# Clock-warming filler matmuls redistributed over the steps of both recurrent loops, and a separate semaphore for clearing the cell state

A Trainium2 kernel in raw Bass, reviewed for correctness before it was run.

## The reference

~~~python
import numpy as np
import jax
import jax.numpy as jnp
def _softmax(x, axis=-1):
    return jax.nn.softmax(x, axis=axis)
def _gelu(x):
    return jax.nn.gelu(x, approximate=True)
def _silu(x):
    return jax.nn.silu(x)
def _sigmoid(x):
    return jax.nn.sigmoid(x)
def _layernorm(x, axis=-1, eps=1e-05):
    m = jnp.mean(x, axis=axis, keepdims=True)
    v = jnp.var(x, axis=axis, keepdims=True)
    return (x - m) / jnp.sqrt(v + eps)
def _scatter_add(tgt, idx, src, axis=0):
    return tgt.at[idx].add(src)
def _segment_sum(src, seg, n):
    return jax.ops.segment_sum(src, seg, n)
kernel_name = 'mk_adaln_attn_ffn_d1_seqx_r8_466056'
def setup_inputs(seed: int=0):
    np.random.seed(seed)
    _w = jnp.asarray
    def _rec_inputs():
        import jax
        import jax.numpy as jnp
        _rk = jax.random.key(seed)
        x = -0.0003929 + 0.9999 * jax.random.normal(jax.random.fold_in(_rk, 1), (16, 128, 128), jnp.float32)
        _lenS = 128 - jax.random.randint(jax.random.fold_in(_rk, 7), (16,), 0, max(1, 128 // 4) + 1, jnp.int32)
        _lenS2 = 128 - jax.random.randint(jax.random.fold_in(_rk, 8), (16,), 0, max(1, 128 // 4) + 1, jnp.int32)
        cond_1024 = 0.00513981 + 1.0024 * jax.random.normal(jax.random.fold_in(_rk, 11), (16, 128), jnp.float32)
        return (x, cond_1024)
    x, cond_1024 = _rec_inputs()
    def _L0_cond_setup():
        import jax, jax.numpy as jnp
        import numpy as np
        D = 128
        H = 128
        key = jax.random.key(seed)
        k1, k2, k3, k4 = jax.random.split(key, 4)
        x = jax.random.normal(k1, (32, 64, D), dtype=jnp.float32)
        h0 = jax.random.normal(k2, (32, H), dtype=jnp.float32)
        Wx = jax.random.normal(k3, (D, 4 * H), dtype=jnp.float32) / jnp.sqrt(float(D))
        Wh = jax.random.normal(k4, (H, 4 * H), dtype=jnp.float32) / jnp.sqrt(float(H))
        b = jnp.zeros((4 * H,), dtype=jnp.float32)
        return {'x': x, 'h0': h0, 'Wx': Wx, 'Wh': Wh, 'b': b}
    _L0_cond_all = _L0_cond_setup()
    _L0_cond_in = {k: v for k, v in _L0_cond_all.items() if k in ('Wx', 'Wh', 'b')}
    del _L0_cond_all
    def _L0_attn_setup():
        import jax, jax.numpy as jnp
        import numpy as np
        import math
        IN_DIM = 128
        LATENT_DIM = 32
        OUT_DIM = 128
        def _kaiming(key, fan_out, fan_in):
            std = math.sqrt(2.0 / fan_in)
            return jax.random.normal(key, (fan_out, fan_in), dtype=jnp.float32) * std
        key = jax.random.key(seed)
        kx, kt, kp, kg = jax.random.split(key, 4)
        x = jax.random.normal(kx, (8, 512, IN_DIM), dtype=jnp.float32)
        W_theta = _kaiming(kt, LATENT_DIM, IN_DIM)
        W_phi = _kaiming(kp, LATENT_DIM, IN_DIM)
        W_g = _kaiming(kg, OUT_DIM, IN_DIM)
        return {'x': x, 'W_theta': W_theta, 'W_phi': W_phi, 'W_g': W_g}
    _L0_attn_all = _L0_attn_setup()
    _L0_attn_in = {k: v for k, v in _L0_attn_all.items() if k in ('W_theta', 'W_phi', 'W_g')}
    del _L0_attn_all
    def _L0_cond2_setup():
        import jax, jax.numpy as jnp
        import numpy as np
        import math
        N, T, D, H = (64, 64, 128, 128)
        key = jax.random.key(seed)
        k1, k2, k3, k4 = jax.random.split(key, 4)
        x = jax.random.normal(k1, (N, T, D), dtype=jnp.float32)
        h0 = jax.random.normal(k2, (N, H), dtype=jnp.float32)
        Wx = jax.random.normal(k3, (D, 4 * H), dtype=jnp.float32) / math.sqrt(D)
        Wh = jax.random.normal(k4, (H, 4 * H), dtype=jnp.float32) / math.sqrt(H)
        b = jnp.zeros((4 * H,), dtype=jnp.float32)
        return {'x': x, 'h0': h0, 'Wx': Wx, 'Wh': Wh, 'b': b}
    _L0_cond2_all = _L0_cond2_setup()
    _L0_cond2_in = {k: v for k, v in _L0_cond2_all.items() if k in ('Wx', 'Wh', 'b')}
    del _L0_cond2_all
    def _L0_ffn_setup():
        import jax, jax.numpy as jnp
        import numpy as np
        HIDDEN = 128
        INTER = 512
        key = jax.random.key(seed)
        k1, k2, k3, k4, k5 = jax.random.split(key, 5)
        hidden_states = jax.random.normal(k1, (4, 256, HIDDEN), dtype=jnp.float32)
        W1 = jax.random.normal(k2, (HIDDEN, INTER), dtype=jnp.float32) * (1.0 / np.sqrt(HIDDEN))
        b1 = jax.random.normal(k3, (INTER,), dtype=jnp.float32) * 0.02
        W2 = jax.random.normal(k4, (INTER, HIDDEN), dtype=jnp.float32) * (1.0 / np.sqrt(INTER))
        b2 = jax.random.normal(k5, (HIDDEN,), dtype=jnp.float32) * 0.02
        return {'hidden_states': hidden_states, 'W1': W1, 'b1': b1, 'W2': W2, 'b2': b2}
    _L0_ffn_all = _L0_ffn_setup()
    _L0_ffn_in = {k: v for k, v in _L0_ffn_all.items() if k in ('W1', 'b1', 'W2', 'b2')}
    del _L0_ffn_all
    return {'x': x, 'cond_1024': cond_1024, 'L0_cond_Wx': _L0_cond_in['Wx'], 'L0_cond_Wh': _L0_cond_in['Wh'], 'L0_cond_b': _L0_cond_in['b'], 'L0_attn_W_theta': _L0_attn_in['W_theta'], 'L0_attn_W_phi': _L0_attn_in['W_phi'], 'L0_attn_W_g': _L0_attn_in['W_g'], 'L0_cond2_Wx': _L0_cond2_in['Wx'], 'L0_cond2_Wh': _L0_cond2_in['Wh'], 'L0_cond2_b': _L0_cond2_in['b'], 'L0_ffn_W1': _L0_ffn_in['W1'], 'L0_ffn_b1': _L0_ffn_in['b1'], 'L0_ffn_W2': _L0_ffn_in['W2'], 'L0_ffn_b2': _L0_ffn_in['b2']}
def reference(x, cond_1024, L0_cond_Wx, L0_cond_Wh, L0_cond_b, L0_attn_W_theta, L0_attn_W_phi, L0_attn_W_g, L0_cond2_Wx, L0_cond2_Wh, L0_cond2_b, L0_ffn_W1, L0_ffn_b1, L0_ffn_W2, L0_ffn_b2):
    import jax
    import jax.numpy as jnp
    def _L0_cond_ref(x, h0, Wx, Wh, b):
        import jax, jax.numpy as jnp
        import numpy as np
        D = 128
        H = 128
        Hdim = h0.shape[1]
        x_proj = jnp.einsum('ntd,df->ntf', x, Wx) + b
        def step(carry, xp_t):
            prev_h, prev_c = carry
            h_bar = xp_t + prev_h @ Wh
            i = jax.nn.sigmoid(h_bar[:, 0:Hdim])
            f = jax.nn.sigmoid(h_bar[:, Hdim:2 * Hdim])
            o = jax.nn.sigmoid(h_bar[:, 2 * Hdim:3 * Hdim])
            g = jnp.tanh(h_bar[:, 3 * Hdim:4 * Hdim])
            next_c = f * prev_c + i * g
            next_h = o * jnp.tanh(next_c)
            return ((next_h, next_c), next_h)
        c0 = jnp.zeros_like(h0)
        xs = jnp.swapaxes(x_proj, 0, 1)
        _, hs = jax.lax.scan(step, (h0, c0), xs)
        return jnp.swapaxes(hs, 0, 1)
    def _L0_attn_ref(x, W_theta, W_phi, W_g):
        import jax, jax.numpy as jnp
        import numpy as np
        import math
        IN_DIM = 128
        LATENT_DIM = 32
        OUT_DIM = 128
        def _kaiming(key, fan_out, fan_in):
            std = math.sqrt(2.0 / fan_in)
            return jax.random.normal(key, (fan_out, fan_in), dtype=jnp.float32) * std
        theta_x = jnp.einsum('bnf,lf->bnl', x, W_theta)
        phi_x = jnp.einsum('bnf,lf->bnl', x, W_phi)
        fun_g_x = jnp.einsum('bnf,of->bno', x, W_g)
        scale = 1.0 / math.sqrt(IN_DIM)
        att = jnp.einsum('bnl,bml->bnm', theta_x, phi_x) * scale
        return jnp.einsum('bnm,bmo->bno', att, fun_g_x)
    def _L0_cond2_ref(x, h0, Wx, Wh, b):
        import jax, jax.numpy as jnp
        import numpy as np
        import math
        N, T, D, H = (64, 64, 128, 128)
        Hdim = h0.shape[1]
        c0 = jnp.zeros_like(h0)
        xW = jnp.einsum('ntd,dk->tnk', x, Wx) + b
        def step(carry, xw_t):
            prev_h, prev_c = carry
            a = xw_t + prev_h @ Wh
            i = jax.nn.sigmoid(a[:, :Hdim])
            f = jax.nn.sigmoid(a[:, Hdim:2 * Hdim])
            o = jax.nn.sigmoid(a[:, 2 * Hdim:3 * Hdim])
            g = jnp.tanh(a[:, 3 * Hdim:])
            next_c = f * prev_c + i * g
            next_h = o * jnp.tanh(next_c)
            return ((next_h, next_c), next_h)
        _, hs = jax.lax.scan(step, (h0, c0), xW)
        return jnp.transpose(hs, (1, 0, 2))
    def _L0_ffn_ref(hidden_states, W1, b1, W2, b2):
        import jax, jax.numpy as jnp
        import numpy as np
        HIDDEN = 128
        INTER = 512
        h = jax.nn.relu(jnp.einsum('bsh,hi->bsi', hidden_states, W1) + b1)
        return jnp.einsum('bsi,ih->bsh', h, W2) + b2
    x = x + _L0_attn_ref(_L0_cond_ref(x, cond_1024, L0_cond_Wx, L0_cond_Wh, L0_cond_b), L0_attn_W_theta, L0_attn_W_phi, L0_attn_W_g)
    x = x + _L0_ffn_ref(_L0_cond2_ref(x, cond_1024, L0_cond2_Wx, L0_cond2_Wh, L0_cond2_b), L0_ffn_W1, L0_ffn_b1, L0_ffn_W2, L0_ffn_b2)
    return x
_drawn_inputs = setup_inputs
def setup_inputs(seed=0):
    import zlib
    import numpy as np
    out = dict(_drawn_inputs(seed))
    spreads = {'L0_cond_b': (0.0, 0.1), 'L0_cond2_b': (0.0, 0.294)}
    factors = {'L0_ffn_b1': 4.233, 'L0_ffn_b2': 2.885}
    for name, (base, spread) in spreads.items():
        noise = np.random.default_rng([zlib.crc32(name.encode()), seed]).standard_normal(out[name].shape)
        drawn = base * np.exp(spread * noise) if base else spread * noise
        out[name] = jnp.asarray(drawn.astype(out[name].dtype))
    for name, factor in factors.items():
        out[name] = (out[name] * factor).astype(out[name].dtype)
    return out
~~~

## The kernel before

This version passed the check below.

~~~python
import math
from contextlib import ExitStack
import concourse.bass as bass
from concourse import mybir
def build(nc, x, cond, l1_wx, l1_wh, l1_b, w_theta, w_phi, w_g,
          l2_wx, l2_wh, l2_b, f_w1, f_b1, f_w2, f_b2, out):
    f32 = mybir.dt.float32
    bf16 = mybir.dt.bfloat16
    f16 = mybir.dt.float16
    ALU = mybir.AluOpType
    ACT = mybir.ActivationFunctionType
    NB, T, D = x.shape
    H = D
    LAT = w_theta.shape[0]
    P = 128
    CH = P // NB
    NCH = T // CH
    ITER = NCH // 2
    STEPS = 2 * CH
    NJ = f_w1.shape[1] // P
    WARM1 = [0, 0, 0, 0, 1, 3, 1, 3]
    WARM2 = [1, 1, 0, 1, 1, 1, 1, 1]
    GI, GF, GO, GG = range(4)
    GATES = [GF, GG, GI, GO]
    GINNER = [GG, GI]
    H_UNIT = 2.0 ** 15
    SC_OUT = 1.0 / math.sqrt(D)
    ctx = ExitStack()
    with ctx:
        def sb(name, shape, dt=f32):
            return ctx.enter_context(nc.sbuf_tensor(name, shape, dt))
        def ps(name):
            return ctx.enter_context(nc.psum_tensor(name, [P, 512], f32))
        def sem(name):
            return ctx.enter_context(nc.semaphore(name))
        x_rows = sb("x_rows", [P, 2, D])
        xT = sb("xT", [P, NCH + 1, P])
        x2T = sb("x2T", [P, NCH + 1, P])
        xin = sb("xin", [P, 2, P])
        xres = sb("xres", [P, 2, P])
        ident = sb("ident", [P, P])
        wx = [sb(f"wx{n}", [P, 4 * H]) for n in (1, 2)]
        wh = [sb(f"wh{n}", [P, 4 * H]) for n in (1, 2)]
        bias = [sb(f"bias{n}", [P, 4]) for n in (1, 2)]
        cond_rows = sb("cond_rows", [NB, H])
        h0 = sb("h0", [P, NB])
        wh_parts = [sb(f"wh_parts{n}", [P, 3, 4 * H], bf16) for n in (1, 2)]
        wh_rest = [sb(f"wh_rest{n}", [P, 4 * H]) for n in (1, 2)]
        whf = [sb(f"whf{n}", [P, H]) for n in (1, 2)]
        wtp = sb("wtp", [P, 2, D])
        wg_rows = sb("wg_rows", [P, D])
        proj = sb("proj", [P, 2, D])
        w1 = sb("w1", [P, NJ * P])
        w2 = sb("w2", [P, NJ, D])
        b1 = sb("b1", [P, NJ])
        b2 = sb("b2", [P, D])
        fgate = sb("fgate", [P, NB])
        ogate = sb("ogate", [P, NB])
        scan = sb("scan", [P, 98])
        h_hi = sb("h_hi", [P, STEPS, NB], f16)
        h_lo = sb("h_lo", [P, STEPS, NB], f16)
        warm = sb("warm", [P, 1])
        warm_w = sb("warm_w", [P, P], bf16)
        warm_x = sb("warm_x", [P, 512], bf16)
        zeros = sb("zeros", [P, 2 * P], bf16)
        ring = sb("ring", [P, STEPS, NB])
        hist = sb("hist", [P, NCH, P])
        rows = sb("rows", [P, 2, 2 * D])
        rows_t = sb("rows_t", [P, NB, 2 * D])
        rows0 = sb("rows0", [P, D])
        proj_at = sb("proj_at", [P, D])
        queries = sb("queries", [P, 2 * P])
        batch_of = sb("batch_of", [NB, P])
        same_batch = sb("same_batch", [P, 2 * P])
        scores = sb("scores", [P, 2 * P])
        p_batch = sb("p_batch", [P, NB, D])
        relu = sb("relu", [P, NJ, P])
        y_sb = sb("y_sb", [P, 2, D])
        gibank = [ps("gibank0"), ps("gibank1")]
        fobank = [ps("fobank0"), ps("fobank1")]
        cell = ps("cell")
        bankU, bankV, bankY = ps("bankU"), ps("bankV"), ps("bankY")
        c_scan, tanhc = cell[:, 0:3 * NB], cell[:, 3 * NB:4 * NB]
        c_psum = c_scan.rearrange("p (b k) -> p b k", k=3)[:, :, 2]
        scan_mul, scan_add = scan[:, 0:3 * NB], scan[:, 3 * NB + 1:6 * NB + 1]
        gi_slots = scan[:, 2:6 * NB + 2].rearrange("p (g b k) -> p g b k", g=2, k=3)[:, :, :, 0]
        fc_slots = scan_add.rearrange("p (b k) -> p b k", k=3)[:, :, 2]
        ident_ready = sem("ident_ready")
        weights2_loaded = sem("weights2_loaded")
        cond_loaded = sem("cond_loaded")
        rows_loaded = [sem("rows_loaded0"), sem("rows_loaded1")]
        x_transposed = sem("x_transposed")
        xT_kept = sem("xT_kept")
        cond_transposed = sem("cond_transposed")
        wtp_cleared = sem("wtp_cleared")
        attn_w_loaded = sem("attn_w_loaded")
        proj_ready = sem("proj_ready")
        consts_ready = sem("consts_ready")
        scan_set = sem("scan_set")
        wx_ready = sem("wx_ready")
        wh_ready = sem("wh_ready")
        bias_ready = sem("bias_ready")
        gate_banks_opened = sem("gate_banks_opened")
        seeded = [sem("seeded1"), sem("seeded2")]
        wx1_loaded = sem("wx1_loaded")
        wh1_loaded = sem("wh1_loaded")
        bias1_loaded = sem("bias1_loaded")
        set2_ready = sem("set2_ready")
        h0_kept = sem("h0_kept")
        rows_kept = sem("rows_kept")
        f_ready = [sem("f_ready1"), sem("f_ready2")]
        gi_ready = [sem("gi_ready1"), sem("gi_ready2")]
        o_ready = [sem("o_ready1"), sem("o_ready2")]
        f_done = [sem("f_done1"), sem("f_done2")]
        gi_done = [sem("gi_done1"), sem("gi_done2")]
        tanh_done = [sem("tanh_done1"), sem("tanh_done2")]
        fc_done = [sem("fc_done1"), sem("fc_done2")]
        c_ready = [sem("c_ready1"), sem("c_ready2")]
        h_ready = [sem("h_ready1"), sem("h_ready2")]
        hi_ready = [sem("hi_ready1"), sem("hi_ready2")]
        lo_ready = [sem("lo_ready1"), sem("lo_ready2")]
        parts_ready = [sem("parts_ready1"), sem("parts_ready2")]
        hist_done = sem("hist_done")
        rows_ready = sem("rows_ready")
        rows_moved = [sem("rows_moved0"), sem("rows_moved1")]
        outer_ready = sem("outer_ready")
        p_kept = sem("p_kept")
        late_attn_ready = sem("late_attn_ready")
        batch_ready = sem("batch_ready")
        queries_ready = sem("queries_ready")
        queries_kept = sem("queries_kept")
        scores_ready = sem("scores_ready")
        scores_kept = sem("scores_kept")
        rows0_ready = sem("rows0_ready")
        rows0_kept = sem("rows0_kept")
        early_attn_ready = sem("early_attn_ready")
        x2_first = sem("x2_first")
        x2_done = sem("x2_done")
        xin_loaded = [sem("xin_loaded0"), sem("xin_loaded1")]
        xres_loaded = [sem("xres_loaded0"), sem("xres_loaded1")]
        x2_projected = sem("x2_projected")
        hidden_ready = sem("hidden_ready")
        relu_done = sem("relu_done")
        relu_act_done = sem("relu_act_done")
        y_ready = sem("y_ready")
        y_copied = sem("y_copied")
        y_stored = [sem("y_stored0"), sem("y_stored1")]
        block = ctx.enter_context(nc.Block())
        def gate_cols(g):
            return slice(g * H, (g + 1) * H)
        x_ctb = x.rearrange("b (c t) d -> c t b d", t=CH)
        out_tb = out.rearrange("b (c t) d -> c t b d", t=CH)
        def split_wh(eng, e, layer):
            done, w, parts, rest = parts_ready[layer], wh[layer], wh_parts[layer], wh_rest[layer]
            e.tensor_scalar(whf[layer][:], w[:, gate_cols(GF)], 1.0 / H_UNIT, None, ALU.mult).then_inc(done, 1)
            e.tensor_scalar(parts[:, 0, :], w[:], 1.0 / H_UNIT, None, ALU.mult).then_inc(done, 1)
            eng.wait_ge(done, 2)
            if layer == 0:
                e.scalar_tensor_tensor(out=rest[:], in0=w[:], scalar=1.0 / H_UNIT, in1=parts[:, 0, :],
                                       op0=ALU.mult, op1=ALU.subtract).then_inc(done, 1)
            else:
                e.tensor_scalar(rest[:], w[:], 1.0 / H_UNIT, None, ALU.mult).then_inc(done, 1)
                eng.wait_ge(done, 3)
                e.tensor_tensor(out=rest[:], in0=rest[:], in1=parts[:, 0, :], op=ALU.subtract).then_inc(done, 1)
            eng.wait_ge(done, 3 + layer)
            e.tensor_copy(parts[:, 1, :], rest[:]).then_inc(done, 1)
            eng.wait_ge(done, 4 + layer)
            e.tensor_tensor(out=parts[:, 2, :], in0=rest[:], in1=parts[:, 1, :], op=ALU.subtract).then_inc(done, 1)
        def start_h(layer):
            nc.vector.memset(h_hi[:, STEPS - 1, :], 0.0).then_inc(hi_ready[layer], 1)
            nc.vector.memset(h_lo[:, STEPS - 1, :], 0.0).then_inc(lo_ready[layer], 1)
            nc.vector.memset(c_psum, 0.0).then_inc(fc_done[layer], 1)
        def load_bias(eng, layer, b, done):
            eng.dma_start(bias[layer][:, 1:4], b[0:3 * H].rearrange("(g p) -> p g", p=P),
                          allow_slow_non_contiguous=True).then_inc(done, 16)
            eng.dma_start(bias[layer][:, 0:1], b[3 * H:4 * H].unsqueeze(1),
                          allow_slow_non_contiguous=True).then_inc(done, 16)
        @block.sync
        def _(sp):
            sp.dma_start(x_rows[:, 0, :], x_ctb[0]).then_inc(rows_loaded[0], 16)
            load_bias(sp, 0, l1_b, bias1_loaded)
            sp.dma_start(cond_rows[:], cond).then_inc(cond_loaded, 16)
            sp.dma_start(x_rows[:, 1, :], x_ctb[1]).then_inc(rows_loaded[1], 16)
            sp.sem_inc(rows_moved[0], 32)
            sp.sem_inc(rows_moved[1], 16)
            def move_rows(c, slot):
                sp.wait_ge(rows_kept, c + 3)
                sp.dma_start(rows_t[c * CH:(c + 1) * CH, :, :], rows[:, slot, :]).then_inc(rows_moved[slot], 16)
            for c in range(NCH):
                if c < NCH - 1:
                    sp.wait_ge(x_transposed, c + 1)
                    sp.dma_start(x_rows[:, c % 2, :], x_ctb[min(c + 2, NCH - 1)]).then_inc(rows_loaded[c % 2], 16)
                if c >= 1:
                    move_rows(c - 1, c % 2)
            move_rows(NCH - 1, 0)
            sp.sem_inc(y_stored[0], 16)
            sp.sem_inc(y_stored[1], 32)
            for slot in range(2):
                sp.sem_inc(xres_loaded[slot], 16)
                sp.sem_inc(xin_loaded[slot], 16)
            sp.wait_ge(x2_done, NB // 4)
            def bring(i, half):
                c = i * 2 + half
                sp.wait_ge(y_ready, c)
                sp.dma_start(xres[:, half:half + 1, :], x2T[:, bass.ds(c, 1), :]).then_inc(xres_loaded[half], 16)
                sp.wait_ge(x2_projected, c)
                sp.dma_start(xin[:, 1 - half:2 - half, :], x2T[:, bass.ds(c + 1, 1), :]
                             ).then_inc(xin_loaded[1 - half], 16)
            def store(c, slot, count):
                sp.wait_ge(y_copied, count + 1)
                sp.dma_start(out_tb[c], y_sb[:, slot, :]).then_inc(y_stored[slot], 16)
            sp.dma_start(xres[:, 1, :], x2T[:, 1, :]).then_inc(xres_loaded[1], 16)
            store(0, 0, 2)
            with sp.Fori(1, ITER) as i:
                bring(i, 0)
                c1 = sp.snap(i * 2 - 1)
                sp.wait_ge(y_copied, c1 + 3)
                sp.dma_start(out_tb[bass.ds(c1, 1)].rearrange("o t b d -> (o t) b d"), y_sb[:, 1, :]
                             ).then_inc(y_stored[1], 16)
                bring(i, 1)
                c2 = sp.snap(i * 2)
                sp.wait_ge(y_copied, c2 + 3)
                sp.dma_start(out_tb[bass.ds(c2, 1)].rearrange("o t b d -> (o t) b d"), y_sb[:, 0, :]
                             ).then_inc(y_stored[0], 16)
            store(NCH - 1, 1, NCH + 1)
            for slot in range(2):
                sp.wait_ge(y_stored[slot], 16 * (NCH // 2 + 1 + slot))
        SET2 = 1 + 3 + 1
        @block.gpsimd
        def _(pool):
            nc.gpsimd.memset(ident[:], 0.0).then_inc(ident_ready, 1)
            pool.wait_ge(ident_ready, 1)
            nc.gpsimd.affine_select(out=ident[:], in_=ident[:], compare_op=ALU.not_equal, fill=1.0, base=0,
                                    pattern=[[-1, P]], channel_multiplier=1).then_inc(ident_ready, 1)
            nc.gpsimd.memset(wtp[:], 0.0).then_inc(wtp_cleared, 1)
            pool.wait_ge(wtp_cleared, 1)
            pool.dma_start(wtp[0:LAT, 0, :], w_theta).then_inc(attn_w_loaded, 16)
            pool.dma_start(wtp[0:LAT, 1, :], w_phi).then_inc(attn_w_loaded, 16)
            pool.dma_start(wg_rows[:], w_g).then_inc(attn_w_loaded, 16)
            load_bias(pool, 1, l2_b, weights2_loaded)
            pool.dma_start(wx[1][:], l2_wx).then_inc(weights2_loaded, 16)
            pool.dma_start(wh[1][:], l2_wh).then_inc(weights2_loaded, 16)
            pool.dma_start(w1[:], f_w1).then_inc(weights2_loaded, 16)
            pool.dma_start(w2[:], f_w2.rearrange("(j p) d -> p j d", p=P)).then_inc(weights2_loaded, 16)
            pool.dma_start(b1[:], f_b1.rearrange("(j p) -> p j", p=P),
                           allow_slow_non_contiguous=True).then_inc(weights2_loaded, 16)
            pool.dma_start(b2[:], f_b2.unsqueeze(0).broadcast_to([P, D])).then_inc(weights2_loaded, 16)
            nc.gpsimd.memset(x2T[:, NCH, :], 0.0).then_inc(set2_ready, 1)
            pool.wait_ge(weights2_loaded, 128)
            for w in (wx[1][:, gate_cols(GG)], wh[1][:, gate_cols(GG)], bias[1][:, 0:1]):
                nc.gpsimd.tensor_scalar(w, w, 2.0, None, ALU.mult).then_inc(set2_ready, 1)
            nc.gpsimd.tensor_scalar(w1[:], w1[:], 1.0 / H_UNIT, None, ALU.mult).then_inc(set2_ready, 1)
            pool.wait_ge(set2_ready, SET2)
            split_wh(pool, nc.gpsimd, 1)
        OUTER_BANKS = [bankU, bankY]
        UP_BANKS = [bankU, cell, gibank[0], fobank[0]]
        @block.tensor
        def _(pe):
            def gate_out(p, g):
                if g in (GF, GO):
                    c0 = P * (g == GO)
                    return fobank[p][:, c0:c0 + P]
                return gibank[p][:, 0:2 * P].rearrange("p (t g b) -> p t g b", g=2, b=NB)[:, :, GINNER.index(g), :]
            def step_out(p, t, g):
                if g in (GF, GO):
                    c0 = P * (g == GO) + NB * t
                    return fobank[p][:, c0:c0 + NB]
                c0 = (2 * t + GINNER.index(g)) * NB
                return gibank[p][:, c0:c0 + NB]
            def moving(tile, g):
                return tile if g in (GF, GO) else tile.rearrange("p (t b) -> p t b", b=NB)
            def project_gate(layer, p, g, tile):
                return nc.tensor.matmul(gate_out(p, g), wx[layer][:, gate_cols(g)], moving(tile, g),
                                        start=False, stop=False, skip_group_check=True)
            def keep_warm(bank, n):
                for _ in range(n):
                    nc.tensor.matmul(bank[:, :], warm_w[:], warm_x[:], start=True, stop=True)
            def initial(layer):
                for g in GATES:
                    nc.tensor.matmul(step_out(0, 0, g), wh[layer][:, gate_cols(g)], h0[:], start=False, stop=True,
                                     skip_group_check=True)
            def step(layer, s, count, fresh=False):
                p, t = s // CH, s % CH
                def passes(h, gs):
                    for g in gs:
                        for part in range(3):
                            last = nc.tensor.matmul(step_out(p, t, g), wh_parts[layer][:, part, gate_cols(g)],
                                                    h[:, (s - 1) % STEPS, :],
                                                    start=False, stop=True, skip_group_check=True)
                    return last
                if fresh:
                    pe.wait_ge(hi_ready[layer], count)
                    passes(h_hi, [GF]).then_inc(f_ready[layer], 1)
                else:
                    pe.wait_ge(h_ready[layer], count)
                    nc.tensor.matmul(step_out(p, t, GF), whf[layer][:], ring[:, (s - 1) % STEPS, :],
                                     start=False, stop=True, skip_group_check=True).then_inc(f_ready[layer], 1)
                pe.wait_ge(hi_ready[layer], count)
                passes(h_hi, [GG, GI])
                pe.wait_ge(lo_ready[layer], count)
                passes(h_lo, [GG, GI]).then_inc(gi_ready[layer], 1)
                pe.wait_ge(f_done[layer], count)
                passes(h_hi, [GO])
                passes(h_lo, [GO]).then_inc(o_ready[layer], 1)
            first_two = hist[:, 0:2, :].rearrange("p c n -> p (c n)")
            pe.wait_ge(consts_ready, 1)
            for bank in (gibank[0], fobank[0], gibank[1], fobank[1]):
                last = nc.tensor.matmul(bank[:, :], warm_w[:], warm_x[:], start=True, stop=True, skip_group_check=True)
            last.then_inc(gate_banks_opened, 1)
            pe.wait_ge(consts_ready, 2)
            pe.wait_ge(ident_ready, 2)
            pe.wait_ge(rows_loaded[0], 16)
            nc.tensor.transpose(bankU[:, 0:P], x_rows[:, 0, :], ident[:]).then_inc(x_transposed, 1)
            pe.wait_ge(batch_ready, 1)
            nc.tensor.matmul(bankY[:, P:2 * P], batch_of[:], batch_of[:], start=True, stop=True)
            keep_warm(bankV, 1)
            nc.tensor.matmul(bankV[:, 0:2 * P], warm_w[:], zeros[:], start=True, stop=True, skip_group_check=True)
            pe.wait_ge(cond_loaded, 16)
            nc.tensor.transpose(bankY[:, 0:NB], cond_rows[:], ident[0:NB, 0:NB]).then_inc(cond_transposed, 1)
            pe.wait_ge(xT_kept, 1)
            pe.wait_ge(wx_ready, 1)
            pe.wait_ge(seeded[0], 2)
            for g in GATES:
                project_gate(0, 0, g, xT[:, 0, :])
            pe.wait_ge(h0_kept, 1)
            pe.wait_ge(wh_ready, 1)
            initial(0)
            pe.wait_ge(attn_w_loaded, 48)
            nc.tensor.matmul(bankY[:, 0:P], wtp[:, 1, :], wtp[:, 0, :], start=True, stop=True)
            nc.tensor.matmul(bankY[:, 2 * P:3 * P], wtp[:, 0, :], wtp[:, 1, :], start=True, stop=True)
            nc.tensor.transpose(bankY[:, P:2 * P], wg_rows[:], ident[:]).then_inc(proj_ready, 1)
            pe.wait_ge(parts_ready[0], 5)
            def row_products(half, bank):
                nc.tensor.matmul(bank[:, 0:2 * D], ring[:, CH * half:CH * half + CH, :].rearrange("p t b -> p (t b)"),
                                 proj[:].rearrange("p a n -> p (a n)"), start=True, stop=True).then_inc(rows_ready, 1)
            def score_products(c0, keys, q0, n):
                return nc.tensor.matmul(bankY[:, 2 * P + c0:2 * P + c0 + n], keys, queries[:, q0:q0 + n],
                                        start=True, stop=True)
            def early_attention(values, c0, q0, n):
                return nc.tensor.matmul(bankV[:, q0:q0 + n], values, scores[:, c0:c0 + n],
                                        start=False, stop=True, skip_group_check=True)
            with pe.Fori(0, ITER) as i:
                for s in range(STEPS):
                    p, t = s // CH, s % CH
                    step(0, s, i * STEPS + (s + 1))
                    if t == 0:
                        pe.wait_ge(rows_loaded[1 - p], i * 16 + 16 * (p + 1))
                        nc.tensor.transpose(bankU[:, 0:P], x_rows[:, 1 - p, :], ident[:]).then_inc(x_transposed, 1)
                    if t == 1:
                        pe.wait_ge(rows_kept, i * 2 + (p + 1))
                        row_products(1 - p, bankY)
                    if t == 2:
                        pe.wait_ge(xT_kept, i * 2 + (p + 2))
                        nc.tensor.matmul(bankU[:, 0:2 * P], proj_at[:], first_two, start=True, stop=True
                                         ).then_inc(queries_ready, 1)
                    if t in (3, 5):
                        if t == 3:
                            pe.wait_ge(seeded[0], i * 4 + (2 * p + 4))
                        rhs = xT[:, bass.ds(i * 2 + (p + 1), 1), :].rearrange("p c n -> p (c n)")
                        for g in {3: GATES[0:2], 5: GATES[2:4]}[t]:
                            project_gate(0, 1 - p, g, rhs)
                    if t == 4:
                        pe.wait_ge(queries_kept, i * 2 + (p + 1))
                        pe.wait_ge(rows_kept, i * 2 + (p + 2))
                        score_products(0, ring[:, CH * (1 - p):CH * (2 - p), :].rearrange("p t b -> p (t b)"), 0, 2 * P
                                       ).then_inc(scores_ready, 1)
                    if t == 6:
                        pe.wait_ge(scores_kept, i * 2 + (p + 1))
                        early_attention(rows[:, p, D:2 * D], 0, 0, 2 * P)
                    keep_warm(bankU, WARM1[t])
            pe.wait_ge(set2_ready, SET2)
            last_keys = ring[:, CH:STEPS, :].rearrange("p t b -> p (t b)")
            pe.wait_ge(h_ready[0], T + 1)
            score_products(0, last_keys, 0, P).then_inc(scores_ready, 1)
            row_products(1, bankU)
            pe.wait_ge(seeded[1], 2)
            initial(1)
            pe.wait_ge(scores_kept, NCH + 1)
            pe.wait_ge(rows_kept, NCH + 2)
            early_attention(rows[:, 0, D:2 * D], 0, 0, P).then_inc(early_attn_ready, 1)
            pe.wait_ge(x2_first, 1)
            for g in GATES:
                last = project_gate(1, 0, g, x2T[:, 0, :])
            last.then_inc(x2_projected, 1)
            pe.wait_ge(parts_ready[1], 6)
            def outer_pair(q):
                if q >= 2:
                    pe.wait_ge(p_kept, q - 1)
                for k in range(2):
                    last = nc.tensor.matmul(OUTER_BANKS[q % len(OUTER_BANKS)][:, P * k:P * k + P],
                                            rows_t[:, 2 * q + k, 0:D], rows_t[:, 2 * q + k, D:2 * D],
                                            start=True, stop=True)
                last.then_inc(outer_ready, 1)
            hist_b = hist[:, 2:NCH, :].rearrange("p c (t b) -> p b (c t)", b=NB)
            LATE = T - STEPS
            def attend_quad(q):
                pe.wait_ge(p_kept, 2 * q + 2)
                if q >= 2:
                    pe.wait_ge(x2_done, q - 1)
                elif q == 1:
                    pe.wait_ge(p_kept, NB // 2)
                for k in range(4):
                    last = nc.tensor.matmul((bankV, bankY)[q % 2][:, LATE * k:LATE * k + LATE],
                                            p_batch[:, 4 * q + k, :],
                                            hist_b[:, 4 * q + k, :], start=True, stop=True)
                last.then_inc(late_attn_ready, 1)
            def ffn_up(half, j, bank=bankU):
                return nc.tensor.matmul(bank[:, P * j:P * j + P],
                                        w1[:, j * P:j * P + P],
                                        ring[:, CH * half:CH * half + CH, :].rearrange("p t b -> p (t b)"),
                                        start=True, stop=True)
            def ffn_down(j):
                return nc.tensor.matmul(bankY[:, 0:D], relu[:, j, :], w2[:, j, :], start=False, stop=(j == NJ - 1))
            def residual(x2):
                return nc.tensor.matmul(bankY[:, 0:D], x2, ident[:], start=True, stop=False)
            for s in range(STEPS):
                step(1, s, s + 1, fresh=(s == 0))
                if s == 0:
                    nc.tensor.matmul(bankU[:, 0:D], hist[:, 0, :], proj[:, 1, :], start=True, stop=True
                                     ).then_inc(rows0_ready, 1)
                    score_products(0, last_keys, P, P)
                    score_products(P, hist[:, 0, :], P, P).then_inc(scores_ready, 1)
                if s == 2:
                    pe.wait_ge(scores_kept, NCH + 2)
                    pe.wait_ge(rows0_kept, 1)
                    early_attention(rows[:, 0, D:2 * D], 0, P, P)
                    early_attention(rows0[:], P, P, P).then_inc(early_attn_ready, 1)
                    keep_warm(bankU, 1)
                if s == 3:
                    pe.wait_ge(rows_moved[1], 16 * (ITER + 1))
                    pe.wait_ge(rows_moved[0], 16 * (ITER + 2))
                if s in (3, 4, 5, 6):
                    outer_pair(2 * s - 6)
                    outer_pair(2 * s - 5)
                if s == 4:
                    pe.wait_ge(seeded[1], 4)
                    pe.wait_ge(x2_first, 2)
                if s in (4, 5, 6, 7):
                    last = project_gate(1, 1, GATES[s - 4], x2T[:, 1, :])
                if s == 7:
                    last.then_inc(x2_projected, 1)
                if s in (7, 8, 9, 10):
                    attend_quad(s - 7)
                if s == 11:
                    for j in range(NJ):
                        last = ffn_up(0, j)
                    last.then_inc(hidden_ready, 2)
                if s == 12:
                    pe.wait_ge(x2_done, NB // 4)
                    residual(x2T[:, 0, :])
                if s in (13, 14, 15):
                    if s == 13:
                        pe.wait_ge(seeded[1], 6)
                    for g in {13: GATES[0:1], 14: GATES[1:2], 15: GATES[2:4]}[s]:
                        last = project_gate(1, 0, g, x2T[:, 2, :])
                if s == 15:
                    last.then_inc(x2_projected, 1)
                if s == 13:
                    pe.wait_ge(relu_done, 4 + 2)
                    ffn_down(0)
                    ffn_down(1)
                if s == 14:
                    pe.wait_ge(relu_done, 4 + 4)
                    ffn_down(2)
                    ffn_down(3).then_inc(y_ready, 2)
                if s >= 13:
                    keep_warm(bankV, 1 + 2 * (s == 15))
            with pe.Fori(1, ITER) as i:
                for s in range(STEPS):
                    p, t = s // CH, s % CH
                    step(1, s, i * STEPS + (s + 1))
                    c = i * 2 + p
                    if t == 0:
                        for j in range(2):
                            ffn_up(1 - p, j)
                    if t == 1:
                        for j in range(2, 4):
                            last = ffn_up(1 - p, j)
                        last.then_inc(hidden_ready, 1)
                    if t == 2:
                        pe.wait_ge(xres_loaded[1 - p], i * 16 + 16)
                        pe.wait_ge(y_copied, c + 1)
                        residual(xres[:, 1 - p, :])
                    if t == 4:
                        pe.wait_ge(relu_done, c * 4 + 2)
                        ffn_down(0)
                        ffn_down(1)
                    if t == 5:
                        pe.wait_ge(relu_done, c * 4 + 4)
                        ffn_down(2)
                        ffn_down(3).then_inc(y_ready, 1)
                    if t == 2:
                        pe.wait_ge(xin_loaded[1 - p], i * 16 + 16)
                    if t in (2, 3, 6, 7):
                        g = {2: GF, 3: GG, 6: GI, 7: GO}[t]
                        if t == 2:
                            pe.wait_ge(seeded[1], i * 4 + (2 * p + 4))
                        last = project_gate(1, 1 - p, g, xin[:, 1 - p, :])
                    if t == 7:
                        last.then_inc(x2_projected, 1)
                    keep_warm(bankV, WARM2[t])
            pe.wait_ge(xres_loaded[1], 16 * (ITER + 1))
            pe.wait_ge(y_copied, NCH + 1)
            residual(xres[:, 1, :])
            pe.wait_ge(hi_ready[1], T + 1)
            for j in range(NJ):
                ffn_up(1, j, UP_BANKS[j]).then_inc(hidden_ready, 1)
            for j in range(NJ):
                if j % 2 == 0:
                    pe.wait_ge(relu_done, 4 * NCH + 1 + j // 2)
                else:
                    pe.wait_ge(relu_act_done, 1 + j // 2)
                last = ffn_down(j)
            last.then_inc(y_ready, 1)
        @block.scalar
        def _(act):
            act.dma_start(wh[0][:], l1_wh).then_inc(wh1_loaded, 16)
            act.dma_start(wx[0][:], l1_wx).then_inc(wx1_loaded, 16)
            act.wait_ge(ident_ready, 2)
            nc.scalar.activation(warm[:], ident[:, 0:1], ACT.Sigmoid)
            act.wait_ge(x_transposed, 1)
            nc.scalar.copy(xT[:, 0, :], bankU[:, 0:P]).then_inc(xT_kept, 1)
            act.wait_ge(cond_transposed, 1)
            nc.scalar.copy(h0[:], bankY[:, 0:NB])
            nc.scalar.copy(same_batch[:].rearrange("p (c n) -> p c n", c=2),
                           bankY[:, P:2 * P].unsqueeze(1).broadcast_to([P, 2, P])).then_inc(h0_kept, 1)
            act.wait_ge(proj_ready, 1)
            nc.scalar.mul(proj[:, 0, :], bankY[:, 0:P], SC_OUT / H_UNIT ** 2)
            nc.scalar.mul(proj_at[:], bankY[:, 2 * P:3 * P], SC_OUT / H_UNIT ** 2)
            nc.scalar.mul(proj[:, 1, :], bankY[:, P:2 * P], 1.0 / H_UNIT).then_inc(rows_kept, 1)
            def step(layer, s, n):
                p, t = s // CH, s % CH
                n1 = n + 1
                act.wait_ge(f_ready[layer], n1)
                nc.scalar.activation(fgate[:], fobank[p][:, NB * t:NB * t + NB],
                                     ACT.Sigmoid).then_inc(f_done[layer], 1)
                act.wait_ge(gi_ready[layer], n1)
                nc.scalar.activation(gi_slots,
                                     gibank[p][:, 2 * NB * t:2 * NB * (t + 1)].rearrange("p (g b) -> p g b", g=2),
                                     ACT.Tanh, scale=0.5).then_inc(gi_done[layer], 1)
                act.wait_ge(o_ready[layer], n1)
                nc.scalar.activation(ogate[:], fobank[p][:, P + NB * t:P + NB * t + NB],
                                     ACT.Sigmoid).then_inc(tanh_done[layer], 1)
                act.wait_ge(c_ready[layer], n1)
                nc.scalar.activation(tanhc, c_psum, ACT.Tanh,
                                     scale=0.5).then_inc(tanh_done[layer], 1)
            def keep_rows(slot, i, c, bank=bankY):
                act.wait_ge(rows_moved[slot], i * 16 + 16)
                act.wait_ge(rows_ready, c + 1)
                nc.scalar.copy(rows[:, slot, :], bank[:, 0:2 * D]).then_inc(rows_kept, 1)
            with act.Fori(0, ITER) as i:
                for s in range(STEPS):
                    step(0, s, i * STEPS + s)
                    p, t = s // CH, s % CH
                    if t == 1:
                        c = act.snap(i * 2 + (p + 1))
                        act.wait_ge(x_transposed, i * 2 + (p + 2))
                        nc.scalar.copy(xT[:, bass.ds(c, 1), :].rearrange("p c n -> p (c n)"),
                                       bankU[:, 0:P]).then_inc(xT_kept, 1)
                    if t == 2:
                        keep_rows(p, i, i * 2 + p)
                    if t == 3:
                        act.wait_ge(queries_ready, i * 2 + (p + 1))
                        nc.scalar.copy(queries[:], bankU[:, 0:2 * P]).then_inc(queries_kept, 1)
            keep_rows(0, ITER, NCH, bankU)
            for s in range(STEPS):
                step(1, s, s)
                if s == 0:
                    act.wait_ge(rows0_ready, 1)
                    nc.scalar.copy(rows0[:], bankU[:, 0:D]).then_inc(rows0_kept, 1)
                if s in (3, 4, 5, 6):
                    for q in (2 * s - 6, 2 * s - 5):
                        act.wait_ge(outer_ready, q + 1)
                        nc.scalar.copy(p_batch[:, 2 * q:2 * q + 2, :].rearrange("p a n -> p (a n)"),
                                       OUTER_BANKS[q % 2][:, 0:2 * D]).then_inc(p_kept, 1)
            with act.Fori(1, ITER) as i:
                for s in range(STEPS):
                    step(1, s, i * STEPS + s)
            for j in (1, 3):
                act.wait_ge(hidden_ready, NCH + 1 + j)
                nc.scalar.activation(relu[:, j, :], UP_BANKS[j][:, P * j:P * j + P], ACT.Relu,
                                     bias=b1[:, j:j + 1]).then_inc(relu_act_done, 1)
        @block.vector
        def _(dve):
            def seed_gi(layer, p):
                nc.vector.tensor_copy(gibank[p][:, 0:2 * P].rearrange("p (t g b) -> p t g b", g=2, b=NB),
                                      bias[layer][:, 0:2].unsqueeze(1).unsqueeze(3).broadcast_to([P, CH, 2, NB])
                                      ).then_inc(seeded[layer], 1)
            def seed_fo(layer, p):
                nc.vector.tensor_copy(fobank[p][:, 0:2 * P].rearrange("p (g n) -> p g n", g=2),
                                      bias[layer][:, 2:4].unsqueeze(2).broadcast_to([P, 2, P])
                                      ).then_inc(seeded[layer], 1)
            nc.vector.memset(warm_w[:], 1.0)
            nc.vector.memset(warm_x[:], 1.0).then_inc(consts_ready, 1)
            nc.vector.memset(zeros[:], 0.0).then_inc(consts_ready, 1)
            nc.vector.memset(ring[:, CH:STEPS, :], 0.0).then_inc(h_ready[0], 1)
            nc.vector.memset(hist[:, 0:2, :], 0.0)
            dve.wait_ge(ident_ready, 2)
            nc.vector.tensor_copy(batch_of[:].rearrange("p (t b) -> p t b", b=NB),
                                  ident[0:NB, 0:NB].unsqueeze(1).broadcast_to([NB, CH, NB])).then_inc(batch_ready, 1)
            nc.vector.memset(scan[:], 1.0).then_inc(scan_set, 1)
            dve.wait_ge(scan_set, 1)
            nc.vector.memset(scan_mul.rearrange("p (b k) -> p b k", k=3)[:, :, 0], 0.0).then_inc(scan_set, 1)
            start_h(0)
            dve.wait_ge(bias1_loaded, 32)
            nc.vector.tensor_scalar(bias[0][:, 0:1], bias[0][:, 0:1], 2.0, None, ALU.mult).then_inc(bias_ready, 1)
            dve.wait_ge(gate_banks_opened, 1)
            dve.wait_ge(bias_ready, 1)
            seed_gi(0, 0)
            seed_fo(0, 0)
            dve.wait_ge(wh1_loaded, 16)
            nc.vector.tensor_scalar(wh[0][:, gate_cols(GG)], wh[0][:, gate_cols(GG)], 2.0, None,
                                    ALU.mult).then_inc(wh_ready, 1)
            dve.wait_ge(wx1_loaded, 16)
            nc.vector.tensor_scalar(wx[0][:, gate_cols(GG)], wx[0][:, gate_cols(GG)], 2.0, None,
                                    ALU.mult).then_inc(wx_ready, 1)
            dve.wait_ge(wh_ready, 1)
            split_wh(dve, nc.vector, 0)
            def step(layer, s, n):
                n1 = n + 1
                dve.wait_ge(f_done[layer], n1)
                nc.vector.tensor_tensor(out=fc_slots, in0=fgate[:], in1=c_psum,
                                        op=ALU.mult).then_inc(fc_done[layer], 1)
                dve.wait_ge(fc_done[layer], n + 2)
                dve.wait_ge(gi_done[layer], n1)
                nc.vector.tensor_tensor_scan(out=c_scan, data0=scan_mul, data1=scan_add, initial=0.0,
                                             op0=ALU.mult, op1=ALU.add).then_inc(c_ready[layer], 1)
                dve.wait_ge(tanh_done[layer], n * 2 + 2)
                nc.vector.scalar_tensor_tensor(out=ring[:, s, :], in0=tanhc, scalar=H_UNIT, in1=ogate[:],
                                               op0=ALU.mult, op1=ALU.mult).then_inc(h_ready[layer], 1)
                nc.vector.scalar_tensor_tensor(out=h_hi[:, s, :], in0=tanhc, scalar=H_UNIT, in1=ogate[:],
                                               op0=ALU.mult, op1=ALU.mult).then_inc(hi_ready[layer], 1)
                dve.wait_ge(hi_ready[layer], n + 2)
                nc.vector.tensor_tensor(out=h_lo[:, s, :], in0=ring[:, s, :], in1=h_hi[:, s, :],
                                        op=ALU.subtract).then_inc(lo_ready[layer], 1)
            def keep_scores(n):
                nc.vector.tensor_tensor(out=scores[:, 0:n], in0=bankY[:, 2 * P:2 * P + n], in1=same_batch[:, 0:n],
                                        op=ALU.mult).then_inc(scores_kept, 1)
            def early_x2(c):
                dve.wait_ge(early_attn_ready, c + 1)
                nc.vector.tensor_tensor(out=x2T[:, c, :], in0=bankV[:, P * c:P * c + P], in1=xT[:, c, :],
                                        op=ALU.add).then_inc(x2_first, 1)
            with dve.Fori(0, ITER) as i:
                for s in range(STEPS):
                    step(0, s, i * STEPS + s)
                    p, t = s // CH, s % CH
                    if t == 1:
                        seed_gi(0, 1 - p)
                    if t == 2:
                        seed_fo(0, 1 - p)
                    if t == 5:
                        dve.wait_ge(scores_ready, i * 2 + (p + 1))
                        keep_scores(2 * P)
                    if t == CH - 1:
                        c = dve.snap(i * 2 + p)
                        nc.vector.tensor_copy(hist[:, bass.ds(c, 1), :].rearrange("p c n -> p (c n)"),
                                              ring[:, CH * p:CH * p + CH, :].rearrange("p t b -> p (t b)")
                                              ).then_inc(hist_done, 1)
            dve.wait_ge(set2_ready, SET2)
            seed_gi(1, 0)
            seed_fo(1, 0)
            dve.wait_ge(scores_ready, NCH + 1)
            keep_scores(P)
            dve.wait_ge(lo_ready[0], T + 1)
            start_h(1)
            dve.sem_inc(h_ready[1], 1)
            early_x2(0)
            def late_x2(q):
                dve.wait_ge(late_attn_ready, q + 1)
                nc.vector.tensor_tensor(out=late(x2T)[:, 4 * q:4 * q + 4],
                                        in0=(bankV, bankY)[q % 2][:, 0:4 * (T - STEPS)].rearrange(
                                            "p (b c t) -> p b c t", b=4, t=CH),
                                        in1=late(xT)[:, 4 * q:4 * q + 4], op=ALU.add).then_inc(x2_done, 1)
            def late(tile):
                return tile[:, 2:NCH, :].rearrange("p c (t b) -> p b c t", b=NB)
            dve.sem_inc(y_copied, 2)
            dve.sem_inc(relu_done, 4)
            def relu_block(j, bank=bankU):
                nc.vector.tensor_scalar(relu[:, j, :], bank[:, P * j:P * j + P],
                                        b1[:, j:j + 1], 0.0, ALU.add, ALU.max).then_inc(relu_done, 1)
            for s in range(STEPS):
                step(1, s, s)
                if s == 0:
                    dve.wait_ge(scores_ready, NCH + 2)
                    keep_scores(2 * P)
                if s == 1:
                    seed_gi(1, 1)
                    seed_fo(1, 1)
                if s == 2:
                    early_x2(1)
                if s in (7, 8, 9, 10):
                    late_x2(s - 7)
                if s == 11:
                    seed_gi(1, 0)
                    seed_fo(1, 0)
                if s == 12:
                    dve.wait_ge(hidden_ready, 2)
                    relu_block(0)
                    relu_block(1)
                if s == 13:
                    relu_block(2)
                    relu_block(3)
                if s == 15:
                    dve.wait_ge(y_stored[0], 16)
                    dve.wait_ge(y_ready, 2)
                    nc.vector.tensor_tensor(out=y_sb[:, 0, :], in0=bankY[:, 0:D], in1=b2[:],
                                            op=ALU.add).then_inc(y_copied, 1)
            with dve.Fori(1, ITER) as i:
                for s in range(STEPS):
                    p, t = s // CH, s % CH
                    step(1, s, i * STEPS + s)
                    c = i * 2 + p
                    if t == 0:
                        seed_gi(1, 1 - p)
                    if t == 1:
                        seed_fo(1, 1 - p)
                    if t == 2:
                        dve.wait_ge(hidden_ready, c + 1)
                        relu_block(0)
                        relu_block(1)
                    if t == 3:
                        relu_block(2)
                        relu_block(3)
                    if t == 6:
                        dve.wait_ge(y_stored[1 - p], i * 16 + 16)
                        dve.wait_ge(y_ready, c + 1)
                        nc.vector.tensor_tensor(out=y_sb[:, 1 - p, :], in0=bankY[:, 0:D], in1=b2[:],
                                                op=ALU.add).then_inc(y_copied, 1)
            for j in (0, 2):
                dve.wait_ge(hidden_ready, NCH + 1 + j)
                relu_block(j, UP_BANKS[j])
            dve.wait_ge(y_stored[1], 16 * ITER + 16)
            dve.wait_ge(y_ready, NCH + 1)
            nc.vector.tensor_tensor(out=y_sb[:, 1, :], in0=bankY[:, 0:D], in1=b2[:], op=ALU.add).then_inc(y_copied, 1)
_INS = ['x', 'cond_1024', 'L0_cond_Wx', 'L0_cond_Wh', 'L0_cond_b', 'L0_attn_W_theta', 'L0_attn_W_phi', 'L0_attn_W_g',
        'L0_cond2_Wx', 'L0_cond2_Wh', 'L0_cond2_b', 'L0_ffn_W1', 'L0_ffn_b1', 'L0_ffn_W2', 'L0_ffn_b2']
def kernel(**inputs):
    import numpy as _np
    import concourse.bacc as _bacc
    from concourse import mybir as _mybir
    from concourse.bass_utils import run_bass_kernel_spmd as _run
    nc = _bacc.Bacc("TRN2", target_bir_lowering=False, num_devices=1)
    arrays, args = {}, []
    for name in _INS:
        a = _np.ascontiguousarray(inputs[name])
        arrays[f"in_{name}_dram"] = a
        args.append(nc.dram_tensor(f"in_{name}_dram", a.shape, _mybir.dt.from_np(a.dtype), kind="ExternalInput").ap())
    x = inputs['x']
    out = nc.dram_tensor("out_0_dram", tuple(x.shape), _mybir.dt.float32, kind="ExternalOutput").ap()
    build(nc, *args, out)
    r = _run(nc, [arrays], core_ids=[0])
    return r.results[0]["out_0_dram"]
~~~

## The change

The change spreads the dummy matmuls that keep the PE array clocked up more evenly over the eight steps of each half trip, through new `WARM1` and `WARM2` tables, so that no step leaves TensorE idle for long. It also gives the clearing of the cell state its own semaphore, `c_cleared`, which `start_h` waits on directly. `fc_done` then counts only the forget products. The scan in each step can wait for `gi_done` first and for `fc_done` at `n1` after it.

~~~diff
--- before.py
+++ after.py
@@ -17,10 +17,10 @@
     NCH = T // CH
     ITER = NCH // 2
     STEPS = 2 * CH
     NJ = f_w1.shape[1] // P
-    WARM1 = [0, 0, 0, 0, 1, 3, 1, 3]
-    WARM2 = [1, 1, 0, 1, 1, 1, 1, 1]
+    WARM1 = [2, 1, 1, 1, 1, 1, 1, 3]
+    WARM2 = [1, 1, 1, 2, 1, 1, 2, 2]
     GI, GF, GO, GG = range(4)
     GATES = [GF, GG, GI, GO]
     GINNER = [GG, GI]
     H_UNIT = 2.0 ** 15
@@ -114,8 +114,9 @@
         f_done = [sem("f_done1"), sem("f_done2")]
         gi_done = [sem("gi_done1"), sem("gi_done2")]
         tanh_done = [sem("tanh_done1"), sem("tanh_done2")]
         fc_done = [sem("fc_done1"), sem("fc_done2")]
+        c_cleared = sem("c_cleared")
         c_ready = [sem("c_ready1"), sem("c_ready2")]
         h_ready = [sem("h_ready1"), sem("h_ready2")]
         hi_ready = [sem("hi_ready1"), sem("hi_ready2")]
         lo_ready = [sem("lo_ready1"), sem("lo_ready2")]
@@ -168,9 +169,10 @@
             e.tensor_tensor(out=parts[:, 2, :], in0=rest[:], in1=parts[:, 1, :], op=ALU.subtract).then_inc(done, 1)
         def start_h(layer):
             nc.vector.memset(h_hi[:, STEPS - 1, :], 0.0).then_inc(hi_ready[layer], 1)
             nc.vector.memset(h_lo[:, STEPS - 1, :], 0.0).then_inc(lo_ready[layer], 1)
-            nc.vector.memset(c_psum, 0.0).then_inc(fc_done[layer], 1)
+            nc.vector.memset(c_psum, 0.0).then_inc(c_cleared, 1)
+            nc.vector.wait_ge(c_cleared, layer + 1)
         def load_bias(eng, layer, b, done):
             eng.dma_start(bias[layer][:, 1:4], b[0:3 * H].rearrange("(g p) -> p g", p=P),
                           allow_slow_non_contiguous=True).then_inc(done, 16)
             eng.dma_start(bias[layer][:, 0:1], b[3 * H:4 * H].unsqueeze(1),
@@ -620,10 +622,10 @@
                 n1 = n + 1
                 dve.wait_ge(f_done[layer], n1)
                 nc.vector.tensor_tensor(out=fc_slots, in0=fgate[:], in1=c_psum,
                                         op=ALU.mult).then_inc(fc_done[layer], 1)
-                dve.wait_ge(fc_done[layer], n + 2)
                 dve.wait_ge(gi_done[layer], n1)
+                dve.wait_ge(fc_done[layer], n1)
                 nc.vector.tensor_tensor_scan(out=c_scan, data0=scan_mul, data1=scan_add, initial=0.0,
                                              op0=ALU.mult, op1=ALU.add).then_inc(c_ready[layer], 1)
                 dve.wait_ge(tanh_done[layer], n * 2 + 2)
                 nc.vector.scalar_tensor_tensor(out=ring[:, s, :], in0=tanhc, scalar=H_UNIT, in1=ogate[:],
~~~

## The check

The check is the build for the chip, then a run in the instruction-level simulator with its race detector on. The run must end, and the outputs must be finite and agree with the reference within bounds. The ways it can end:

A. it passes
B. a data race: two accesses to the same memory (SBUF, PSUM or DRAM) that nothing orders, a PSUM bank conflict among them
C. a semaphore race: a wait that different increments can meet, or an increment or clear that is not ordered with a wait and can change what the wait sees
D. deadlock or hang: instructions wait on each other for ever, whether the build finds the cycle, the simulator stops, or the run times out
E. NaN or inf turns up in an output or on the way
F. wrong values: finite, but they differ from the reference by more than the check allows
G. a read of memory that was never written or still holds another tile's data, or an access out of bounds
H. the build refuses the kernel: no space, an operand or instruction that the hardware rules do not allow, or a check of the builder such as low-precision accumulation
I. the chip stops the program with an error

## The review, before the run

**Cell-state semaphore.** `start_h` now increments `c_cleared`, once per layer, and waits for `layer + 1`, so values 1 and 2 meet waits 1 and 2. `fc_done[layer]` starts at 0 and gains one per step. Before the scan of step n it stands at n+1, and the wait is `n1 = n + 1`. No other code waits on `fc_done`. The clear is now explicitly ordered before the first read of `c_psum`. Swapping the `gi_done` and `fc_done` waits changes nothing, since both must hold before the scan. One more semaphore stays below the 256 on the core, of which some are reserved.

**WARM2.** In the layer-2 loop, `keep_warm(bankV, WARM2[t])` writes a bank whose last reader is `late_x2`. PE waits for `x2_done` at `NB // 4` before that loop starts. Nothing in the loop reads `bankV`, so any count there is safe.

**WARM1.** In the layer-1 loop the filler goes to `bankU`, and `keep_warm` writes `bank[:, :]`, all 512 columns. `bankU[:, 0:P]` carries the next transposed x chunk from t=0 to t=1. `bankU[:, 0:2 * P]` carries the queries from t=2 to t=3. The old table was zero for t=0..3. Its first filler came at t=4, after `pe.wait_ge(queries_kept, i * 2 + (p + 1))`. The new table is `[2, 1, 1, 1, 1, 1, 1, 3]`.

Take trip i=0, p=0.

- **s=0:** PE transposes `x_rows[:, 1, :]` into `bankU[:, 0:P]`, increments `x_transposed` to 2, then issues two filler matmuls into the same columns. `warm_w` and `warm_x` are ones over K=128, so the chunk becomes 128.0. ACT reads it only in s=1, after `f_ready` of that step, which PE raises after the fillers. That overwrite is ordered, and the data are already wrong.
- **s=1, PE:** PE runs the step, waits for `rows_kept >= 1` (already met by the setup copy), issues `row_products(1, bankY)`, then one filler into `bankU`.
- **s=1, ACT:** ACT waits for `f_ready`, `gi_ready`, `o_ready`, `c_ready` and `x_transposed >= 2`, then executes `nc.scalar.copy(xT[:, bass.ds(c, 1), :]..., bankU[:, 0:P])`. Every PE increment in that list precedes the s=1 filler, so the filler is not ordered before the copy.
- **Other direction:** PE first waits for the copy at t=2, with `pe.wait_ge(xT_kept, i * 2 + (p + 2))`. That is after the filler. The `f_done` and `rows_kept` waits at t=1 do not cover the copy either.

So a PE write and an ACT read of the same PSUM columns are unordered. The Trainium skill's "PSUM — Partial Sum Buffer" treats two engines on one bank and quadrant at once as a collision, with no arbitration.

The pattern repeats for the queries. The t=2 filler overwrites them after `queries_ready`. The t=3 filler races `nc.scalar.copy(queries[:], bankU[:, 0:2 * P])`, because `queries_kept` is waited on only at t=4. Both halves of every trip are affected.

**Checked and safe.**
- Fillers at t=4 to t=7 follow `queries_kept` and precede the next transpose.
- `bankY` and `bankV` receive no layer-1 filler, so `early_attention` keeps its accumulation.
- Waits on `x_transposed`, `xT_kept` and `queries_kept` still match their increments. No new wait can block, so no deadlock appears.
- Shapes and dtypes of the filler are unchanged, and 512 fp32 columns fit one bank.
- The overwritten values are finite, and gates saturate rather than produce NaN.

**Least trust:** `keep_warm(bankU, WARM1[t])` for t in 0..3. A happens-before detector should stop at the s=1 pair in the first trip. If it let that pass, the 128.0 chunks would fail the comparison.

Chances: A 1%, B 86%, C 1%, D 1%, E 1%, F 8%, G 1%, H 1%, I 0%.

Forecast: B

## The result

The version failed with a data race.

~~~text
PsumBankConflict: PSUM bank conflict (core 0): Activation READ(bankU) and the earlier PE WRITE(bankU) both use PSUM bank 5, partitions 0-31, and nothing orders them: the earlier instruction is PE instruction #63 and engine Activation is only synchronized with PE instructions through #61. Two engines may not access one 2048-byte PSUM bank within the same 32-partition quadrant at the same time, reads included and whether or not their bytes overlap (here partitions 0-127 on PE and 0-127 on Activation): the bank is one single-ported RAM per partition and the hardware does not arbitrate. On trn2 the NEFF runs to completion and NRT reports TRAINIUM_NC_ERROR_TYPE_PSUM_COLLISION (NRT_EXEC_COMPLETED_WITH_ERR, code 1004), a colliding read can return corrupted data and a colliding Activation or DVE write is mostly dropped; measured for every pairing of a PE write, an Activation read or write and a DVE read or write in one block, clean across quadrants and across banks. Order the two with a semaphore wait, or put them on different banks. (neuron-cc's scheduler fences such pairs, in a pass concourse does not run; Tile serializes the accesses to each PSUM bank.)
Prior Instruction I-331 :  PE Matmult out=[dt.float32@bankU_set:[[512, 128], [1, 512]]] in=[dt.bfloat16@warm_x_set:[[512, 128], [1, 512]], dt.bfloat16@warm_w_set:[[128, 128], [1, 128]]] start_tensor_calc=True stop_tensor_calc=True tile_size=(128, 128) tile_position=(0, 0) 
Current Instruction I-1780 : ACT TensorCopy out=[dt.float32@xT_set:R[Activation_tmp_1787][[2176, 128], [1, 128]]] in=[dt.float32@bankU_set:[[512, 128], [1, 128]]]  update:S[xT_kept]++1
~~~

## The repair

A later version passed the same check. Against the failing version:

~~~diff
--- before.py
+++ after.py
@@ -274,6 +274,9 @@
             def project_gate(layer, p, g, tile):
                 return nc.tensor.matmul(gate_out(p, g), wx[layer][:, gate_cols(g)], moving(tile, g),
                                         start=False, stop=False, skip_group_check=True)
+            def add_zeros(bank, n):
+                for _ in range(n):
+                    nc.tensor.matmul(bank[:, :], zeros[:, 0:P], warm_x[:], start=False, stop=True, skip_group_check=True)
             def keep_warm(bank, n):
                 for _ in range(n):
                     nc.tensor.matmul(bank[:, :], warm_w[:], warm_x[:], start=True, stop=True)
@@ -316,7 +319,7 @@
             pe.wait_ge(batch_ready, 1)
             nc.tensor.matmul(bankY[:, P:2 * P], batch_of[:], batch_of[:], start=True, stop=True)
             keep_warm(bankV, 1)
-            nc.tensor.matmul(bankV[:, 0:2 * P], warm_w[:], zeros[:], start=True, stop=True, skip_group_check=True)
+            nc.tensor.matmul(bankV[:, :], zeros[:, 0:P], warm_x[:], start=True, stop=True, skip_group_check=True)
             pe.wait_ge(cond_loaded, 16)
             nc.tensor.transpose(bankY[:, 0:NB], cond_rows[:], ident[0:NB, 0:NB]).then_inc(cond_transposed, 1)
             pe.wait_ge(xT_kept, 1)
@@ -369,7 +372,7 @@
                     if t == 6:
                         pe.wait_ge(scores_kept, i * 2 + (p + 1))
                         early_attention(rows[:, p, D:2 * D], 0, 0, 2 * P)
-                    keep_warm(bankU, WARM1[t])
+                    add_zeros(bankV, WARM1[t])
             pe.wait_ge(set2_ready, SET2)
             last_keys = ring[:, CH:STEPS, :].rearrange("p t b -> p (t b)")
             pe.wait_ge(h_ready[0], T + 1)
~~~

## Which parts matter

Each of these was run through the same check:

- only the part of the repair at lines 277 to 277 (from `def keep_warm(bank, n):`) of the failing version: failed with a data race, as before
- only the part of the repair at lines 319 to 319 (from `nc.tensor.matmul(bankV[:, 0:2 * P], warm_w[:], zeros[:], start=True, s`) of the failing version: failed with a data race, as before
- the repair without its part at lines 319 to 319 (from `nc.tensor.matmul(bankV[:, 0:2 * P], warm_w[:], zeros[:], start=True, s`) of the failing version: passed the check
- the repair without its part at lines 372 to 372 (from `keep_warm(bankU, WARM1[t])`) of the failing version: failed with a data race, as before

## Why

**The fault.** The layer-1 loop ends each step with `keep_warm(bankU, WARM1[t])`. Each filler is a `start=True` matmul of ones by ones over `bank[:, :]`, all 512 columns.

`bankU` is not scratch during the first four steps of a half trip. The x chunk transposed at t=0 stays in `bankU[:, 0:P]` until ACT copies it in step t=1. The queries written at t=2 stay in `bankU[:, 0:2 * P]` until ACT copies them in step t=3.

The old `WARM1` had zeros for t=0..3. Its first filler came at t=4, behind `pe.wait_ge(queries_kept, i * 2 + (p + 1))`. The new table `[2, 1, 1, 1, 1, 1, 1, 3]` puts fillers inside both live ranges.

**The message.** Count PE matmuls and transposes from 1.

- Before the loop there are 20: 4 bank openings, the x transpose, the `batch_of` product, 1 filler, the zeroing of `bankV`, the cond transpose, 4 projections, 4 initial products and 3 attention-weight products.
- Step s=0 of trip i=0 has 1 + 6 + 6 + 6 = 19 matmuls, #21 to #39. The transpose is #40 and the two fillers are #41 and #42.
- Step s=1 has 19 more, #43 to #61, and #61 raises `o_ready`. `row_products(1, bankY)` is #62. The filler is #63.

Before its copy into `xT`, ACT waits on `o_ready`, which reaches #61, and on `x_transposed`, which reaches only #40. Its other waits in the step reach no further. This is the message's pair: ACT is synchronized through #61 and the conflicting write is #63. In the other direction, PE first waits for this copy's `xT_kept` increment at t=2, after the filler.

**A second effect the run did not report.** Fillers #41 and #42 come before the copy in proven order, so no race is reported for them. They still replace the chunk with 128.0. The t=2 filler does the same to the queries, and the t=3 filler is unordered against the queries copy. No run isolates these; they are read from the code. They mean that a wait placed only before #63 would not make the values right.

**The repair.** The line that removes the fault is `add_zeros(bankV, WARM1[t])`. The fillers leave `bankU`, so both the collision and the overwrites go.

`bankV` holds the running sum of `early_attention` during this loop, so a `keep_warm` there would destroy it. `add_zeros` multiplies by a zero stationary operand with `start=False`, so it adds nothing where the written bits are set, as they are in the columns that `early_attention` sums. DVE first reads `bankV` in `early_x2`, behind `early_attn_ready`, after the loop. This is a cure and not a silencing: the repaired kernel passed, value comparison included, and the conflict no longer exists.

- The definition of `add_zeros` alone fails as before, since nothing calls it. It is needed only because the call needs it.
- The repair without the call fails as before.
- The change at line 319, which zeroes all of `bankV`, is not needed: the repair without it passed, and it alone failed. The columns past 256 are not read until `attend_quad` rewrites them with `start=True`.
- `WARM2`, `c_cleared` and the reordered waits stay in the passing version, so they are not the cause. The `WARM1` counts also stay. The trouble was those counts with `bankU` as their target.

Setting the first four `WARM1` entries back to zero, with `bankU` kept, should also remove the fault (not run).

## On a chip

It would do harm on a chip: the tool message and the PSUM page of the Trainium skill both say that colliding accesses to one bank and quadrant are not arbitrated and that the reader can get wrong data, with the run ending in an error status. By the code, even without a collision, the t=0 fillers overwrite the transposed chunk before ACT copies it, so the result would be wrong anyway.

## The review in hindsight

The review was right in letter and in place. The step that decided it was following `bankU` from writer to reader across step boundaries and noticing that the old table was zero where the bank was live: "The old table was zero for t=0..3."

It then checked which PE increments ACT had waited on before the copy: "Every PE increment in that list precedes the s=1 filler". The tool's #61 and #63 agree with that.

It also kept apart the ordered overwrite at s=0, which a race detector cannot report, and the unordered one at s=1, which it does. That explains why the data race came before the value comparison. It rightly cleared `c_cleared` and `WARM2`, both of which survive in the passing version.

## What to carry to other kernels

A dummy matmul is a real write to its whole output, so a change to how many fillers run, or when, needs the live range of the target bank checked in every step where a filler now runs. Look for the wait that shows the last reader has finished, and place the filler after it, or send it to a bank that no other engine touches in that loop, once the bank's earlier readers are shown to be done. If that bank holds a running sum that the filler's output covers, the filler must add zeros without `start=True`, and the sum's written bits must be set, since where a bit is clear such a matmul overwrites. Ordering alone is not enough when the filler lands between the producer and the consumer: it then overwrites the data with no race to report.
